# A change to a kernel

A Trainium2 kernel in raw Bass. Each change is traced through the code before it is run; then its result is given, and at the end why.

## The inputs

The reference program's inputs, by name, type and shape:

~~~text
x: float32 [2, 256, 512]
ctx_1024: float32 [2, 512, 128]
mask_SxS2_ff0: float32 [256, 512]
L0_attn_q_weight: float32 [512, 512]
L0_attn_q_scale: float32 [512]
L0_attn_k_weight: float32 [128, 512]
L0_attn_k_scale: float32 [128]
L0_attn_v_weight: float32 [128, 512]
L0_attn_v_scale: float32 [128]
L0_attn_o_weight: float32 [512, 512]
L0_attn_o_scale: float32 [512]
L0_ffn_qweight: int32 [8, 512, 16]
L0_ffn_lut4: float32 [512, 16]
L0_ffn_lut8: float32 [512, 256]
L0_ffn_bias: float32 [512]
~~~

## The kernel

This version passes the check below. Parts that the changes do not touch are left out, as marked.

~~~python
import itertools
import math
from contextlib import ExitStack
import concourse.bass as bass
from concourse import mybir
F32 = mybir.dt.float32
BF16 = mybir.dt.bfloat16
I32 = mybir.dt.int32
U8 = mybir.dt.uint8
ALU = mybir.AluOpType
ACT = mybir.ActivationFunctionType
AX = mybir.AxisListType
P = 128
B, S, D = 2, 256, 512
T2 = 512
H, G, HD = 32, 8, 16
R = H // G
N = B * S
NT = N // P
DT = D // P
QT = S // P
KV = G * HD
VW = 32
# ... lines 24 to 26 left out
KR = SLOTS * HD
# ... lines 28 to 30 left out
HT = P // HD
EPS = 1e-5
LOWEST = -3.4e38
HUGE = 1e6
# ... lines 35 to 41 left out
UNITS = 2 * B * G
SM_RING = 3
# ... lines 44 to 49 left out
T_RING = 2
A_RING = 3
Q_SENDS = ((0, 0, 1), (0, 1, 2), (0, 2, 4), (1, 0, 2), (1, 2, 4))
Q_FIRST = 3
# ... lines 54 to 62 left out
LAG = {"norm_x2": 0, "keep_x1": 0, "project_a": 0, "project_o": 0, "ffn": 0, "turn_x1": 0, "second_x1": 0, "third_x1": 0, "turn_o": 0, "turn_x2": 0, "turn_w": 0}
X1_PARTS = ("turn_x1", "second_x1", "third_x1")
Q_STEPS = 14
FIRST_LEAF = 7
# ... lines 67 to 73 stand in the diff
def batch(u):
    return u // G % B
def group(u):
    return u % G
def key_tiles(u):
    return (T2 if layer(u) else S) // P
def first_chunk(u):
    return sum(key_tiles(v) for v in range(u))
def fills(u):
    return R * QT if layer(u) else R
def row_block(u, i):
    return i % R * QT + i // R
# ... lines 86 to 121 left out
def table_pace():
# ... lines 123 to 132 left out
    for u in range(UNITS):
        for k in range(key_tiles(u)):
# ... lines 135 to 139 left out
            if done >= 0:
                whole = sum(step[0] == "leaf" for step in steps[:merges[done]])
                at, half = slots[whole - 1]
# ... lines 143 to 151 left out
def kernel_body(nc, x_tok, x_T, wq_T, wkv_T, wo_T, scales_in, v_scale, o_scale,
                ctx, ctx_T, mask, qweight, lut4, bias, out):
    SIDE = {c: [] for c in range(2 * first_chunk(UNITS) + 2)}
    def side_at(c, what, t, half=1):
        SIDE[2 * c + half].append((what, t))
    for b in range(B):
        for n, t in enumerate(range(b * QT, (b + 1) * QT)):
# ... lines 159 to 162 left out
            late = b < B - 1
# ... lines 164 to 166 left out
    LAST = 2 * first_chunk(UNITS) + 1
    SIDE[LAST].sort(key=lambda s: ("norm_x2", "turn_x2", "ffn").index(s[0]))
# ... lines 169 to 175 left out
    with ExitStack() as stack:
        def sb(name, shape, dt=F32):
            return stack.enter_context(nc.sbuf_tensor(name, shape, dt))
        def sem(name):
            return stack.enter_context(nc.semaphore(name))
        ident = sb("ident", [P, P])
        ones = sb("ones", [P, P])
        xT = sb("xT", [P, DT, N])
        wqT = sb("wqT", [P, DT, D])
        wkvT = sb("wkvT", [P, DT, 2 * KV])
        woT = sb("woT", [P, DT, D])
        x = sb("x", [P, NT, D])
        O = sb("O", [P, NT, D])
        QA = sb("QA", [P, B, HT, DT, S], BF16)
        KA1 = sb("KA1", [P, G, N], BF16)
        KA2 = sb("KA2", [P, G, B * T2], BF16)
        V1 = sb("V1", [P, NT, G, VW])
        V2 = sb("V2", [P, B * T2 // P, G, VW])
        SM = sb("SM", [P, SM_RING, R * QT, T2])
# ... lines 195 to 202 left out
        vo_scales = maskq[:].rearrange("p q t -> p (q t)")[:, 0:KV + D]
# ... lines 204 to 210 left out
        biasb = sb("biasb", [P, D])
        oT = sb("oT", [P, DT, P])
        tmp2 = sb("tmp2", [P, D])
        parts = sb("parts", [P, 3, DT, S], BF16)
        minus = sb("minus", [P, P], BF16)
        tmp = sb("tmp", [P, D])
        bound = sb("bound", [P, 6])
        fits = sb("fits", [P, 3], I32)
        limit = sb("limit", [P, 6])
# ... lines 220 to 225 stand in the diff
        def free(slot, start, size):
            return SM[:, slot].rearrange("p a t -> p (a t)")[:, start:start + size]
        wq_raw = free(0, 0, DT * D).rearrange("p (i o) -> p i o", i=DT)
        wkv_raw = free(0, DT * D, DT * 2 * KV).rearrange("p (i o) -> p i o", i=DT)
        abs_q = free(0, DT * (D + 2 * KV), D)
        abs_kv = free(0, DT * (D + 2 * KV) + D, 2 * KV)
        wo_raw = free(1, 0, DT * D).rearrange("p (i o) -> p i o", i=DT)
        cT = free(1, DT * D, B * T2)
        cN = free(1, DT * D + B * T2, B * T2)
        qf = (free(2, 0, DT * S).rearrange("p (o n) -> p o n", o=DT), SM[:, 2, DT:2 * DT, S:T2])
        kf = free(2, 2 * T2, N)
        abs_o = SM[:, 2, DT + 1:DT + 1 + D // S, 0:S]
        sv = free(2, 3 * T2, KV)
        identb = free(2, 3 * T2 + KV, P // 2).bitcast(BF16)
        mxb = free(2, 3 * T2 + KV + P // 2, QT * P).bitcast(BF16).rearrange("p (a q n) -> p a q n", a=2, q=QT)
        so = tmp[:]
        B_COL = 8
        q_parts = [flat[:, 0:3 * DT * S].rearrange("p (s o n) -> p s o n", s=3, o=DT)
                   for flat in (O[:].rearrange("p t d -> p (t d)").bitcast(BF16), x[:].rearrange("p t d -> p (t d)").bitcast(BF16))]
        k_parts = V2[:].rearrange("p a g v -> p (a g v)").bitcast(BF16)[:, 0:3 * N].rearrange("p (s n) -> p s n", s=3)
        c_parts = free(0, 0, DT * D).bitcast(BF16)[:, 0:3 * B * T2].rearrange("p (s n) -> p s n", s=3)
        bit = masks[:].rearrange("p o c w b -> p o c (w b)").bitcast(U8).rearrange("p o c (w b k) -> p o c w k b", w=WORDS, k=4)
        OT = wkvT[:, 0, :]
        x2T = wkvT[:, 1:3, :].rearrange("p a (b n) -> p (a b) n", n=P)
        w_low = xT
        def place(n, o):
            return w_low[:, o] if n < 0 else wqT[:, n] if n < DT else leaf[:, n - DT]
        def x1_part(what, t):
            return parts[:, X1_PARTS.index(what), :, t % QT * P:(t % QT + 1) * P]
        def by_dim(row):
            return row.rearrange("p (o d h) -> p o h d", o=DT, d=HD)
        def inputs(row):
            return row.rearrange("p (w k b) -> p w k b", w=WORDS, k=4)
        w_lowT = wqT
        PT = stack.enter_context(nc.psum_tensor("PT", [P, T_RING, 512], F32))
        PA = stack.enter_context(nc.psum_tensor("PA", [P, A_RING, 512], F32))
        PO = stack.enter_context(nc.psum_tensor("PO", [P, 512], F32))
        maxima_rows = [PO[VW * j:VW * j + MX_PARTS, S:2 * S].bitcast(BF16).rearrange("p (r n) -> p r n", r=2) for j in range(2)]
        PM = stack.enter_context(nc.psum_tensor("PM", [P, 512], F32))
        PS = stack.enter_context(nc.psum_tensor("PS", [P, 512], F32))
        Q_BANKS = (PT[:, 0, :], PT[:, 1, :], PO[:], PS[:])
# ... lines 267 to 272 stand in the diff
        ld_x = [sem(f"ld_x{b}") for b in range(B)]
        ld_wq_first = sem("ld_wq_first")
        ld_wq_rest = sem("ld_wq_rest")
# ... lines 276 to 278 left out
        ld_wo = sem("ld_wo")
# ... lines 280 to 283 left out
        const_ready = sem("const_ready")
# ... lines 285 to 293 left out
        signs = sem("signs")
# ... lines 295 to 299 left out
        q_ready = sem("q_ready")
        q_out = sem("q_out")
        v_out = sem("v_out")
# ... lines 303 to 308 left out
        qa_ready = [sem(f"qa_ready{n}") for n in range(len(Q_SENDS))]
        ka1_ready = [sem(f"ka1_ready{b}") for b in range(B)]
# ... lines 311 to 316 left out
        pv_done = sem("pv_done")
        po_free = sem("po_free")
        pm_full = sem("pm_full")
        pm_free = sem("pm_free")
# ... lines 321 to 323 left out
        x1_kept = sem("x1_kept")
        x2_ready = sem("x2_ready")
        qa2_first = [sem(f"qa2_first{b}") for b in range(B)]
# ... lines 327 to 332 stand in the diff
        def send_q(eng, n):
            b, o0, o1 = Q_SENDS[n]
            eng.wait_ge(q_split, 2 + n + (n >= K_LATE))
            for s in range(SLOTS):
                dma_tile(eng, QA[s * HD:(s + 1) * HD, b, :, o0:o1, :], q_parts[b][:, Q_PART[s], o0:o1, :], qa_ready[n])
        @block.sync
        def _(sp):
# ... lines 340 to 342 left out
            dma_tile(sp, xT[:, :, 0:S], x_rows[:, :, 0:S], ld_x[0])
            dma_tile(sp, wq_raw[:, :, 0:P], wq_rows[:, :, 0:P], ld_wq_first)
            dma_tile(sp, xT[:, :, S:N], x_rows[:, :, S:N], ld_x[1])
# ... lines 346 to 363 left out
            sp.wait_ge(c_split, B * T2 // C_COLS)
# ... lines 365 to 370 left out
            for b in range(B):
                sp.wait_ge(ps_free, PS_USE[(X1_PARTS[-1], QT * (b + 1) - 1)] + 1)
                sp.wait_ge(a_full, first_fill(G * (b + 1)))
                sp.wait_ge(t_full, 2 * first_chunk(G * (b + 1)))
                rows_of_x1(b, 0, EARLY * R * HD // P, qa2_first[b])
                rows_of_x1(b, EARLY * R * HD // P, DT, qa2_rest[b])
            for t in range(NT):
                sp.wait_ge(y_ready, t + 1)
                dma_tile(sp, out[t * P:(t + 1) * P, :], O[:, t, :], y_sent)
            sp.wait_ge(y_sent, 16 * NT)
        @block.gpsimd
        def _(pool):
            own = [0]
            def link(ins):
                own[0] += 1
                ins.then_inc(pool_own, 1)
                pool.wait_ge(pool_own, own[0])
            nc.gpsimd.memset(ones[:], 1.0)
            link(nc.gpsimd.memset(ident[:], 0.0))
            nc.gpsimd.affine_select(out=ident[:], in_=ident[:], compare_op=ALU.not_equal, fill=1.0, base=0,
                                    pattern=[[-1, P]], channel_multiplier=1).then_inc(const_ready, 1)
            link(nc.gpsimd.memset(V1[:], 0.0))
            nc.gpsimd.memset(V1[:, :, :, HD:HD + 1], 1.0).then_inc(const_ready, 1)
            pool.wait_ge(const_ready, 2)
            nc.gpsimd.memset(KA1[KR:KRM], -1.0).then_inc(const_ready, 1)
            pool.wait_ge(const_ready, 3)
            link(nc.gpsimd.memset(mxb, 0.0))
            nc.gpsimd.tensor_copy(identb, ident[:]).then_inc(const_ready, 1)
            nc.gpsimd.tensor_scalar(minus[:], ident[:], -(HD ** 0.5), None, ALU.mult).then_inc(const_ready, 1)
# ... lines 400 to 410 left out
            def split_context():
                pool.wait_ge(signs, 5)
                link(nc.gpsimd.tensor_tensor(wo_raw[:, 0:2], wo_raw[:, 0:2], wo_raw[:, 2:4], ALU.add))
                yield
                nc.gpsimd.tensor_tensor(abs_o, wo_raw[:, 0].rearrange("p (a o) -> p a o", o=S),
                                        wo_raw[:, 1].rearrange("p (a o) -> p a o", o=S), ALU.add).then_inc(wo_sums, 1)
# ... lines 417 to 419 left out
                pool.wait_ge(signs, 3)
                for n in range(0, B * T2, C_COLS):
                    cols = slice(n, n + C_COLS)
# ... lines 423 to 426 left out
                    nc.gpsimd.tensor_tensor(c_parts[:, 2, cols], cT[:, cols], c_parts[:, 1, cols], ALU.subtract).then_inc(c_split, 1)
# ... lines 428 to 433 left out
                nc.gpsimd.tensor_copy(V2[:, :, :, 0:HD], cN.rearrange("p (t g d) -> p t g d", g=G, d=HD)).then_inc(v2_ready, 1)
                yield
                pool.wait_ge(signs, 5)
                pool.wait_ge(scales, 5)
                for i in range(DT):
                    nc.gpsimd.tensor_tensor(woT[:, i, :], woT[:, i, :], so, ALU.mult).then_inc(wo_scaled, 1)
                    yield
            def clamp(o, n, where, merges_before):
                row = place(where, o)
                clamped[0] += 1
                if clamped[0] > POOL_LEAVES:
                    pool.wait_ge(leaf_signed, clamped[0] - POOL_LEAVES)
                else:
# ... lines 447 to 453 stand in the diff
                                                 ALU.mult, ALU.add))
                nc.gpsimd.tensor_scalar(row, row, clamp_high[:, o, n:n + 1], clamp_low[:, o, n:n + 1],
                                        ALU.min, ALU.max).then_inc(leaf_ready, 1)
            clamped = [0]
            leaves_left = iter(FILLS_LOW)
            def shift(u):
                for i in range(R * QT):
                    pool.wait_ge(sm_ready, first_fill(u) + i + 1)
                    n = row_block(u, i)
                    row = SM[:, u % SM_RING, n, :]
                    nc.gpsimd.tensor_scalar(row, row, -1.0, mx[:, u % MX_RING, n:n + 1], ALU.mult, ALU.add).then_inc(sub_done, 1)
# ... lines 465 to 479 left out
        def _(act):
            own = [0]
            def link(ins):
                own[0] += 1
                ins.then_inc(act_own, 1)
                act.wait_ge(act_own, own[0])
# ... lines 486 to 490 left out
            nc.scalar.activation(wkvT[:], wkv_raw, ACT.Sign).then_inc(signs, 1)
            act.wait_ge(ld_wq_first, 16)
            nc.scalar.activation(wqT[:, :, 0:P], wq_raw[:, :, 0:P], ACT.Sign).then_inc(signs, 1)
            def unload_k(b):
                act.wait_ge(q_ready, 1 + 2 * b)
                act.wait_ge(scales, 1)
                nc.scalar.activation(k_parts[:, 0, b * S:(b + 1) * S], PA[:, b, 0:S], ACT.Copy, scale=wsum[:, DT:DT + 1])
                nc.scalar.activation(kf[:, b * S:(b + 1) * S], PA[:, b, 0:S], ACT.Copy, scale=wsum[:, DT:DT + 1]).then_inc(q_out, 1)
            def unload_q(b, o, ready):
                act.wait_ge(q_ready, ready)
                act.wait_ge(scales, 3 if b or o else 2)
                nc.scalar.activation(q_parts[b][:, 0, o], q_psum(b, o), ACT.Copy, scale=wsum[:, o:o + 1])
                nc.scalar.activation(qf[b][:, o], q_psum(b, o), ACT.Copy, scale=wsum[:, o:o + 1]).then_inc(q_out, 1)
            unload_k(0)
            act.wait_ge(ld_wq_rest, 16)
            nc.scalar.activation(wqT[:, :, P:D], wq_raw[:, :, P:D], ACT.Sign).then_inc(signs, 1)
# ... lines 507 to 520 stand in the diff
                    act.wait_ge(pv_done, c - PT_RING + 1)
                for j in range(2):
                    act.wait_ge(t_full, 2 * c + j + 1)
                    nc.scalar.activation(PTs[:, c % PT_RING, j * 512:(j + 1) * 512], PT[:, (2 * c + j) % T_RING, :],
                                         ACT.Exp, scale=-1.0 if layer(u) else 1.0).then_inc(exp_done, 1)
                    if j == 0:
                        for what, t in SIDE[2 * c]:
# ... lines 528 to 535 left out
            def unload(u):
                act.wait_ge(pv_done, first_chunk(u + 1))
                if u >= 1:
                    act.wait_ge(pm_full, u)
                nc.scalar.activation(OT, PO[:, 0:S], ACT.Copy).then_inc(po_free, 1)
            def side(what, t):
                if what == "keep_x1":
                    act.wait_ge(x1_ready, t + 1)
                    nc.scalar.activation(x[:, t].rearrange("p (o h d) -> p o h d", o=DT, d=HD), by_dim(O[:, t]), ACT.Copy).then_inc(x1_kept, 1)
# ... lines 545 to 547 left out
                turned = ps_bank(what, t).rearrange("p (o n) -> p o n", o=DT)
                if what in ("turn_o", "turn_x2"):
                    nc.scalar.activation(oT2[t % 2], turned, ACT.Copy).then_inc(ps_free, 1)
                if what in X1_PARTS:
# ... lines 552 to 554 left out
                    nc.scalar.activation(x1_part(what, t), turned, ACT.Copy, scale=HD ** -0.5).then_inc(ps_free, 1)
                if what == "turn_w":
                    nc.scalar.activation(w_lowT[:, :, t * P:(t + 1) * P], turned, ACT.Copy).then_inc(ps_free, 1)
            def fill(o, n, where, merges_before):
                if merges_before:
                    act.wait_ge(merged, merges_before)
                nc.scalar.activation(inputs(place(where, o)), bit[:, o, 0], ACT.Identity, scale=clamp_scale[:, o, n:n + 1],
# ... lines 562 to 565 left out
            for u in range(UNITS):
                for k in range(key_tiles(u)):
                    exps(u, k)
                    if u == 0 and k == 0:
                        rows(1)
                    if k == 1 and u + ROWS_AHEAD < L1:
# ... lines 572 to 580 stand in the diff
                        fill(*next(fills_left))
            unload(UNITS - 1)
            for what, t in SIDE[LAST]:
                side(what, t)
        @block.vector
        def _(dve):
            own = [0]
            def link(ins):
                own[0] += 1
                ins.then_inc(dve_own, 1)
                dve.wait_ge(dve_own, own[0])
            def step(ins):
                own[0] += 1
                ins.then_inc(dve_own, 1)
                value = own[0]
                yield
                dve.wait_ge(dve_own, value)
# ... lines 598 to 605 left out
            def scale(total, given, extra, out_):
                link(vec.tensor_scalar(out_, total, 1.0 / D, 1e-8, ALU.mult, ALU.max))
                return vec.scalar_tensor_tensor(out=out_, in0=out_, scalar=extra, in1=given, op0=ALU.mult, op1=ALU.mult)
            dve.wait_ge(ld_scl, 16)
            dve.wait_ge(sums_ready, 1)
            scale(PM[:, DT:DT + 1], scl[:, DT:DT + 1], 1.0, wsum[:, DT:DT + 1]).then_inc(scales, 1)
# ... lines 612 to 614 left out
            vec.tensor_reduce(bound[:, 1:2], abs_q[:, 0:P], AX.X, ALU.add).then_inc(abs_ready, 1)
            def split(src, dst, done):
                yield from step(vec.tensor_tensor(src, src, dst[0], ALU.subtract))
                yield from step(vec.tensor_copy(dst[1], src))
                yield vec.tensor_tensor(dst[2], src, dst[1], ALU.subtract).then_inc(done, 1)
            guards = [0]
            def guard(flag, infinity, *rows, firsts=()):
                def step(ins):
                    guards[0] += 1
                    ins.then_inc(guarded, 1)
                    dve.wait_ge(guarded, guards[0])
                before = guards[0]
                with dve.If_eq(flag, 0):
                    low = guard_tmp[:, 0]
                    high = guard_tmp[:, 1]
                    for row, *first in zip(rows, firsts) if firsts else [(row,) for row in rows]:
                        if len(row.shape) == 3:
                            low, high = (guard_tmp[:, i].rearrange("p (g d) -> p g d", g=G) for i in range(2))
                        step(vec.tensor_scalar(high, row, 0.0, infinity, ALU.max, ALU.min))
                        step(vec.tensor_scalar(low, row, 0.0, -infinity, ALU.min, ALU.max))
                        step(vec.tensor_tensor(low, low, high, ALU.add))
                        step(vec.tensor_scalar(high, row, 0.0, 0.0, ALU.mult, ALU.is_equal))
                        step(vec.copy_predicated(low, high.bitcast(I32), row))
                        step(vec.tensor_copy(row, low))
                        for rounded in first:
                            step(vec.tensor_copy(rounded, low))
                with dve.If_ne(flag, 0):
                    vec.tensor_copy(guard_tmp[0:1, 0, 0:1], ident[0:1, 0:1]).then_inc(guarded, guards[0] - before)
                dve.wait_ge(guarded, guards[0])
            def columns(rows):
                return [rows[:, o, n:n + P] for o in range(rows.shape[1]) for n in range(0, rows.shape[2], P)]
            def finish(steps):
                for _ in steps:
                    pass
            def split_q(n):
                b, o0, o1 = Q_SENDS[n]
                dve.wait_ge(q_out, 2 + b * DT + o1 if n else 2)
                guard(qkv_fits if n else first_fits, HUGE * HD ** -0.5, *columns(qf[b][:, o0:o1]), firsts=columns(q_parts[b][:, 0, o0:o1]))
                return split(qf[b][:, o0:o1], [q_parts[b][:, s, o0:o1] for s in range(3)], q_split)
# ... lines 654 to 665 left out
            scale(PM[:, 0:1], scl[:, 0:1], HD ** -0.5, wsum[:, 0:1]).then_inc(scales, 1)
            link(vec.tensor_scalar(all_w, w_first, w_kv, all_scl, ALU.add, ALU.mult))
            link(vec.tensor_scalar(fits[:, 0:1], all_w, x_first, SAFE / D, ALU.mult, ALU.is_lt))
            first_fits, qkv_fits, o_fits = dve.alloc_register("first_fits"), dve.alloc_register("qkv_fits"), dve.alloc_register("o_fits")
            dve.reg_load(first_fits, fits[0:1, 0:1])
            dve.wait_ge(const_ready, 1)
# ... lines 672 to 674 left out
            link(vec.tensor_reduce(abs_q[:, P:D], wq_raw[:, :, P:D].rearrange("p i o -> p o i"), AX.X, ALU.add, apply_absolute_value=True))
            dve.wait_ge(ld_x[1], 16)
            vec.tensor_reduce(bound[:, 4:5], xT[:, :, S:N], AX.XY, ALU.max, apply_absolute_value=True)
            vec.tensor_reduce(bound[:, 5:6], abs_q[:, P:D], AX.X, ALU.add).then_inc(abs_ready, 1)
            dve.wait_ge(ld_scales, 16 * 2)
            link(vec.tensor_reduce(all_s, vo_scales[:, 0:KV], AX.X, ALU.add, apply_absolute_value=True))
            dve.wait_ge(sums_ready, 3)
            plus_one(4, 6)
            scale(PM[:, 1:DT], scl[:, 1:DT], HD ** -0.5, wsum[:, 1:DT]).then_inc(scales, 1)
            link(vec.tensor_scalar(all_w, w_first, w_kv, w_rest, ALU.add, ALU.add))
            link(vec.tensor_tensor(all_s, all_s, all_scl, ALU.add))
            link(vec.tensor_scalar(all_x, x_first, x_rest, all_s, ALU.add, ALU.mult))
            link(vec.scalar_tensor_tensor(out=most, in0=all_w, scalar=float(D), in1=all_x, op0=ALU.mult, op1=ALU.mult))
# ... lines 688 to 702 stand in the diff
                link(vec.tensor_reduce(all_s, so, AX.X, ALU.add, apply_absolute_value=True))
                link(vec.tensor_scalar(all_s, all_s, 1.0, float(D), ALU.add, ALU.mult))
                link(vec.tensor_tensor(most, most, all_s, ALU.mult))
                vec.tensor_scalar(fits[:, 2:3], most, SAFE, None, ALU.is_lt).then_inc(scales, 2)
                dve.wait_ge(scales, 5)
                dve.reg_load(o_fits, fits[0:1, 2:3])
            def weights():
                yield from split_k(1)
                for n in range(Q_FIRST, len(Q_SENDS)):
                    yield from split_q(n)
                dve.wait_ge(ld_planes, 16)
                for b in range(8):
                    ins = vec.tensor_scalar(masks[:, :, :, :, b], planes[:], b, 0x01010101,
                                            ALU.logical_shift_right, ALU.bitwise_and)
                    if b == 7:
                        ins.then_inc(masks_ready, 1)
                    if b % 2:
                        yield
# ... lines 721 to 724 left out
                vec.tensor_tensor(clamp_high[:], even, odd, ALU.max)
                vec.tensor_tensor(clamp_low[:], even, odd, ALU.min)
                link(vec.tensor_tensor(clamp_bias[:], odd, even, ALU.is_ge))
                link(vec.tensor_scalar(clamp_bias[:], clamp_bias[:], -2.0 * CLAMP, CLAMP, ALU.mult, ALU.add))
                vec.tensor_scalar(clamp_scale[:], clamp_bias[:], -2.0, None, ALU.mult).then_inc(clamps, 1)
                yield
                dve.wait_ge(clamps, 1)
                leaves = 0
                for kind, o, n, into, *source in STEPS_LOW:
                    if kind == "leaf":
                        leaves += 1
                    else:
# ... lines 737 to 739 left out
                        yield
                        dve.wait_ge(merged, merges[0])
            merges = [0]
            def maxima(u, i):
# ... lines 744 to 747 left out
                if layer(u):
                    if u >= L1 + SM_RING:
                        dve.wait_ge(t_full, 2 * first_chunk(u - SM_RING + 1))
# ... lines 751 to 758 left out
                    vec.tensor_tensor_reduce(SM[:, u % SM_RING, n, :], PA[:, f % A_RING, :], maskq[:, n % QT, :], 1.0, LOWEST,
                                             ALU.add, ALU.max, mx[:, u % MX_RING, n:n + 1]).then_inc(sm_ready, 1)
# ... lines 761 to 766 left out
            def normalise(u):
                if u == 0:
                    for n in range(Q_FIRST):
# ... lines 770 to 773 left out
                pm = PM[:, 0:QT * P].rearrange("p (q r v) -> p q r v", q=QT, r=R)
                ready = step(vec.reciprocal(rsum[:], pm[:, :, :, HD:HD + 1]))
                next(ready)
                tick()
                next(ready, None)
                t = batch(u) * QT
# ... lines 780 to 793 stand in the diff
                yield from step(vec.tensor_scalar(guess.bitcast(I32), v.bitcast(I32), 1, None, ALU.logical_shift_right))
                yield from step(vec.tensor_scalar(y.bitcast(I32), guess.bitcast(I32), -1.0, float(ROOT_GUESS), ALU.mult, ALU.add))
                for scaled in ROOT_SCALES:
                    if n == 1:
                        yield from step(vec.scalar_tensor_tensor(out=t1, in0=y, scalar=v, in1=y, op0=ALU.mult, op1=ALU.mult))
                    else:
                        yield from step(vec.tensor_tensor(t1, y, v, ALU.mult))
                        yield from step(vec.tensor_tensor(t1, t1, y, ALU.mult))
                    yield from step(vec.scalar_tensor_tensor(out=y, in0=t1, scalar=-3.0 * scaled ** 2, in1=y, op0=ALU.add, op1=ALU.mult))
                for i in range(n):
                    given = src[i] if len(dst[i].shape) == 2 else src[i].rearrange("p (o h d) -> p o h d", o=DT, d=HD)
                    vec.tensor_scalar(dst[i], given, mv[:, i, 0:1], y[:, i:i + 1], ALU.subtract, ALU.mult).then_inc(ready, 1)
                yield
                dve.wait_ge(ready, t + n)
            def side(what, t):
                if what == "project_o":
# ... lines 810 to 812 left out
                    guard(o_fits, HUGE, *columns(PS[:].rearrange("p (a n) -> p a n", a=1)))
                    vec.tensor_tensor(tmp[:], PS[:], x[:, t], ALU.add).then_inc(ps_free, 1)
                    yield
                    dve.wait_ge(ps_free, PS_USE[(what, t)] + 1)
                    yield from layernorm([tmp[:]], [by_dim(O[:, t])], x1_ready, t)
                if what == "norm_x2":
                    dve.wait_ge(pm_free, B * G + (t // QT + 1) * G)
                    if t < NT - QT:
# ... lines 821 to 832 stand in the diff
                    vec.tensor_tensor(tmp[:], tmp[:], ps_bank(what, t), ALU.add).then_inc(ps_free, 1)
                    yield
                    dve.wait_ge(ps_free, PS_USE[(what, t)] + 1)
                    yield from layernorm([tmp[:]], [O[:, t]], y_ready, t)
            def between():
                for c in sorted(SIDE):
                    for what, t in SIDE[c]:
                        while now[0] < c // 2 + LAG[what]:
                            yield "early"
                        yield from side(what, t)
            def tick():
                next(rest, None)
            work = weights()
            now = [-1]
            rest = between()
# ... lines 848 to 856 stand in the diff
                    output_scales()
                for k in range(key_tiles(u)):
# ... lines 859 to 864 stand in the diff
                    for n in range(max(steps, PACE[first_chunk(u) + k])):
                        if n < PACE[first_chunk(u) + k]:
                            next(work, None)
                        if n < steps:
# ... lines 869 to 874 stand in the diff
                pass
        @block.tensor
        def _(pe):
            mm = nc.tensor.matmul
            def sums(cols, total, n, ready):
                pe.wait_ge(abs_ready, ready)
                if n == 1:
                    last = mm(cols, total, ones[:, 0:1], start=True, stop=True)
                else:
                    last = mm(cols, ones[:], total, start=True, stop=True)
                return last
            pe.wait_ge(const_ready, 1)
            for _ in range(WARM[0]):
                mm(PT[:, 0, 0:P], ones[:], ident[:], start=True, stop=True)
            def project_k(b):
                pe.wait_ge(ld_x[b], 16)
# ... lines 891 to 907 stand in the diff
            sums(PM[:, P:P + KV], abs_kv[:, KV:2 * KV], KV, 1).then_inc(sums_ready, 1)
            pe.wait_ge(scales, 1)
            sums(PM[:, 0:1], abs_q[:, 0:P], 1, 2)
            mm(PM[:, B_COL:B_COL + 4], ones[:], bound[:, 0:4], start=True, stop=True).then_inc(sums_ready, 1)
            pe.wait_ge(signs, 2)
            project_q(0, 0)
            project_k(1)
            pe.wait_ge(signs, 3)
            pe.wait_ge(q_out, 2)
            for o in range(1, DT):
                project_q(0, o)
# ... lines 919 to 921 left out
            mm(PM[:, B_COL + 4:B_COL + 6], ones[:], bound[:, 4:6], start=True, stop=True).then_inc(sums_ready, 1)
            project_q(1, 0)
            project_q(1, 1)
            def scores(u, i):
# ... lines 926 to 942 left out
                if layer(u):
                    h, q = g * R + row_block(u, i) // QT, row_block(u, i) % QT
                    last = mm(PA[:, f % A_RING, :], QA[0:KR, b, h % HT, h // HT, q * P:(q + 1) * P], KA2[0:KR, g, b * T2:(b + 1) * T2], start=True, stop=True)
                else:
                    for q in range(QT):
                        last = mm(PA[:, f % A_RING, q * S:(q + 1) * S], QA[0:KR, b, (g * R + i) % HT, g * R // HT, q * P:(q + 1) * P],
                                  KA1[0:KR, g, b * S:(b + 1) * S], start=True, stop=True)
                last.then_inc(a_full, 1)
            def turn_maxima(u):
                pe.wait_ge(mx_split, u + 1)
                if u == 0:
                    pe.wait_ge(q_out, 2 + DT + 2)
                    pe.wait_ge(const_ready, 4)
                else:
                    pe.wait_ge(rows_out, 2 * u)
                for r in range(R):
                    for q in range(QT):
                        last = nc.tensor.transpose(maxima_rows[r // 2][:, r % 2, q * P:(q + 1) * P],
                                                   mxb[:, u % 2, q, r:r + (MX_PARTS - 1) * R + 1:R], identb,
                                                   tile_position=(0, VW * (r // 2)))
                last.then_inc(rows_full, 1)
            def direct(u, k, j):
# ... lines 965 to 973 left out
                mm(PT[:, n % T_RING, :], KA1[0:KRM, g, b * S + k * P:b * S + (k + 1) * P],
                   QA[0:KRM, b, g * R % HT + 2 * j:g * R % HT + 2 * j + 2, g * R // HT, :], start=True, stop=True).then_inc(t_full, 1)
            def turn(u, k, j):
# ... lines 977 to 979 left out
                for i in range(4 * j, 4 * j + 4):
                    if k == 0:
                        pe.wait_ge(sub_done, R * QT * (u - L1) + i // QT + (i % QT) * R + 1)
                    last = nc.tensor.transpose(PT[:, n % T_RING, (i % 4) * P:(i % 4 + 1) * P],
                                               SM[:, u % SM_RING, i, k * P:(k + 1) * P], ident[:])
                last.then_inc(t_full, 1)
            def product(u, k):
# ... lines 987 to 992 left out
                V = V2 if layer(u) else V1
                if u == B * G and k == 0:
                    pe.wait_ge(v2_ready, 1)
                for r in range(R):
                    last = mm(PO[VW * r:VW * (r + 1), 0:S], V[:, batch(u) * key_tiles(u) + k, group(u), :],
                              PTs[:, c % PT_RING, r * S:(r + 1) * S], start=(k == 0), stop=(k == key_tiles(u) - 1),
                              tile_position=(0, VW * r))
                last.then_inc(pv_done, 1)
            def warm(bank, times):
                for _ in range(times):
                    mm(bank[:, 0:P], ones[:], ident[:], start=True, stop=True)
# ... lines 1004 to 1007 left out
                    pe.wait_ge(scales, 5)
                else:
                    pe.wait_ge(ps_free, n)
            def turn_unit(u):
                pe.wait_ge(po_free, u + 1)
                if u == 0:
                    pe.wait_ge(v_out, NT)
                else:
                    pe.wait_ge(pm_free, u)
                for q in range(QT):
                    last = nc.tensor.transpose(PM[:, q * P:(q + 1) * P], OT[:, q * P:(q + 1) * P], ident[:])
                last.then_inc(pm_full, 1)
            def side(what, t):
                if what in ("norm_x2", "keep_x1"):
                    return
                tile = oT if t % 2 == 0 else x2T
                if what == "project_a":
# ... lines 1025 to 1027 left out
                    for i in range(DT // 2):
                        mm(PS[:], tile[:, i, :], woT[:, i, :], start=(i == 0), stop=False)
                    return
                if what == "project_o":
                    for i in range(DT // 2, DT):
                        last = mm(PS[:], tile[:, i, :], woT[:, i, :], start=False, stop=(i == DT - 1))
                    last.then_inc(ps_full, 1)
                    return
                n = PS_USE[(what, t)]
                if what == "turn_o":
                    pe.wait_ge(pm_free, (t // QT + 1) * G)
                if what == "turn_x1":
                    pe.wait_ge(x1_ready, t + 1)
                if what == "turn_x2":
                    pe.wait_ge(x2_ready, t + 1)
                if what == "turn_w":
                    pe.wait_ge(merged, (LUT // 2 - 1) * DT)
                if what in X1_PARTS[1:]:
                    pe.wait_ge(const_ready, 5)
# ... lines 1047 to 1054 stand in the diff
                    last = mm(bank.rearrange("p (o n) -> p o n", o=DT), minus[:], x1_part(X1_PARTS[X1_PARTS.index(what) - 1], t),
                              start=False, stop=True, skip_group_check=True)
                elif what == "turn_x1":
                    for i in range(DT):
                        last = mm(bank[:, i * P:(i + 1) * P], O[:, t, i * P:(i + 1) * P], ident[:],
                                  start=(i == 0), stop=(i == DT - 1), is_transpose=True)
                else:
                    src = {"turn_o": O, "turn_x2": x, "turn_w": w_low}[what]
                    for i in range(DT):
                        last = nc.tensor.transpose(bank[:, i * P:(i + 1) * P], src[:, t, i * P:(i + 1) * P], ident[:])
# ... lines 1065 to 1071 stand in the diff
            for u in range(UNITS):
                ahead = upcoming(u)
                for k in range(key_tiles(u)):
                    due = ahead[k * len(ahead) // key_tiles(u):(k + 1) * len(ahead) // key_tiles(u)]
                    for j in range(2):
# ... lines 1077 to 1082 left out
                        if j == 0:
                            for what, t in SIDE[2 * (first_chunk(u) + k)]:
# ... lines 1085 to 1087 left out
                        product(u, k - 1)
                    elif k == 0 and u >= 1:
                        product(u - 1, key_tiles(u - 1) - 2)
# ... lines 1091 to 1099 stand in the diff
                        mm(PS[:], ones[:], abs_o, start=True, stop=True).then_inc(sums_ready, 1)
                    if k == 1 and u >= 1:
                        turn_unit(u - 1)
                    if k == 1 and u + ROWS_AHEAD < L1:
                        turn_maxima(u + ROWS_AHEAD)
                    for what, t in SIDE[2 * (first_chunk(u) + k) + 1]:
                        side(what, t)
            product(UNITS - 1, key_tiles(UNITS - 1) - 2)
            product(UNITS - 1, key_tiles(UNITS - 1) - 1)
            turn_unit(UNITS - 1)
            pe.wait_ge(exp_done, 2 * first_chunk(UNITS))
            warm(PT[:, 0], WARM[1])
            for what, t in SIDE[LAST]:
# ... lines 1113 to 1143 left out
~~~

## The check

Each version is built for the chip and then run in the instruction-level simulator with its race detector on. The run must end, and the outputs must be finite and agree with the reference within bounds. A version can fail by a data race, a semaphore race, a deadlock, NaN or inf, wrong values, a read of memory that it has not written, or a refusal by the build. The simulator fills memory that was never written with NaN and refuses most reads of bytes that still belong to an earlier tile.

## Change 1, to the kernel above

~~~diff
--- before.py
+++ after.py
@@ -67,7 +67,7 @@
 POOL_UNITS = range(FIRST_LEAF, L1 - 2)
 POOL_LEAVES = 2 * len(POOL_UNITS)
 CLAMP = 2.0 ** 125
-WARM = (28, 28)
+WARM = (17, 18)
 C_COLS = 256
 def layer(u):
     return u // (B * G)
@@ -220,6 +220,7 @@
         product_of = sb("product_of", [P, 4])
         guard_tmp = sb("guard_tmp", [P, 2, P])
         stats = sb("stats", [P, QT, 6])
+        late_stats = sb("late_stats", [P, QT, 2, 6])
         mv = sb("mv", [P, QT, 2])
         var = sb("var", [P, QT])
         root = sb("root", [P, 3, QT])
@@ -267,6 +268,8 @@
         def q_psum(b, o):
             return Q_BANKS[2 * b + o // 2][:, (o % 2) * S:(o % 2 + 1) * S]
         LAST_BANKS = {("turn_x2", NT - 1): PA[:, 0], ("ffn", NT - 2): PA[:, 1], ("ffn", NT - 1): PT[:, 0]}
+        def half_bank(t, half):
+            return PA[:, 1 + half, 0:S] if t == NT - QT else PT[:, half, 0:S]
         def ps_bank(what, t):
             return LAST_BANKS.get((what, t), PS[:])
         ld_planes = sem("ld_planes")
@@ -327,6 +330,7 @@
         qa2_rest = [sem(f"qa2_rest{b}") for b in range(B)]
         y_ready = sem("y_ready")
         y_sent = sem("y_sent")
+        ffn_half = sem("ffn_half")
         block = stack.enter_context(nc.Block())
         def dma_tile(eng, dst, src, s):
             eng.dma_start(dst, src).then_inc(s, 16)
@@ -447,7 +451,7 @@
                     if clamped[0] == 1:
                         pool.wait_ge(clamps, 1)
                         pool.wait_ge(masks_ready, 1)
-                        pool.wait_ge(q_ready, 3 + B * DT)
+                        pool.wait_ge(q_ready, 4 + B * DT)
                     if merges_before:
                         pool.wait_ge(merged, merges_before)
                     link(nc.gpsimd.tensor_scalar(inputs(row), bit[:, o, 0], clamp_scale[:, o, n:n + 1], clamp_bias[:, o, n:n + 1],
@@ -507,14 +511,13 @@
             unload_q(0, 0, 2)
             unload_k(1)
             send_q(act, 0)
+            act.wait_ge(ld_wo, 16)
+            link(nc.scalar.activation(woT[:], wo_raw, ACT.Sign))
             unload_q(0, 1, 4)
             unload_q(0, 2, 6)
             unload_q(0, 3, 6)
             unload_q(1, 0, 8)
             unload_q(1, 1, 8)
-            act.wait_ge(ld_wo, 16)
-            link(nc.scalar.activation(woT[:], wo_raw, ACT.Sign))
-            nc.scalar.activation(wo_raw, wo_raw, ACT.Abs).then_inc(signs, 2)
             def exps(u, k):
                 c = first_chunk(u) + k
                 if c >= PT_RING:
@@ -572,9 +575,11 @@
                         rows(u + ROWS_AHEAD)
                     if k == 0 and u >= 1:
                         unload(u - 1)
-                    if (u, k) == (1, 0):
-                        unload_q(1, 2, 3 + B * DT)
-                        unload_q(1, 3, 3 + B * DT)
+                    if (u, k) == (0, 0):
+                        nc.scalar.activation(wo_raw, wo_raw, ACT.Abs).then_inc(signs, 2)
+                    if (u, k) == (3, 1):
+                        unload_q(1, 2, 4 + B * DT)
+                        unload_q(1, 3, 4 + B * DT)
                     for what, t in SIDE[2 * (first_chunk(u) + k) + 1]:
                         side(what, t)
                     for _ in range(FILL_PACE.get(first_chunk(u) + k, 0)):
@@ -688,15 +693,16 @@
             link(vec.tensor_scalar(fits[:, 1:2], most, SAFE, None, ALU.is_lt))
             dve.reg_load(qkv_fits, fits[0:1, 1:2])
             finish(split_q(1))
-            def values():
-                link(scale(PM[:, P:P + KV], vo_scales[:, 0:KV], 1.0, sv))
-                dve.wait_ge(const_ready, 2)
-                dve.wait_ge(q_ready, 9)
-                for t in range(NT):
+            def values(b):
+                if b == 0:
+                    link(scale(PM[:, P:P + KV], vo_scales[:, 0:KV], 1.0, sv))
+                    dve.wait_ge(const_ready, 2)
+                dve.wait_ge(q_ready, 9 + b)
+                for t in range(b * QT, (b + 1) * QT):
                     vec.tensor_tensor(V1[:, t, :, 0:HD], PS[:, t * KV:(t + 1) * KV].rearrange("p (g d) -> p g d", g=G),
                                       sv.rearrange("p (g d) -> p g d", g=G), ALU.mult).then_inc(v_out, 1)
-                dve.wait_ge(v_out, NT)
-                guard(qkv_fits, HUGE, *[V1[:, t, :, 0:HD] for t in range(NT)])
+                dve.wait_ge(v_out, (b + 1) * QT)
+                guard(qkv_fits, HUGE, *[V1[:, t, :, 0:HD] for t in range(b * QT, (b + 1) * QT)])
             def output_scales():
                 dve.wait_ge(sums_ready, 4)
                 link(scale(PS[:], vo_scales[:, KV:KV + D], 1.0, so))
@@ -780,14 +786,24 @@
                 vec.tensor_tensor(
                     O[:, t:t + QT, group(u) * R * HD:(group(u) + 1) * R * HD].rearrange("p q (r d) -> p q r d", r=R),
                     pm[:, :, :, 0:HD], rsum[:].broadcast_to([P, QT, R, HD]), ALU.mult).then_inc(pm_free, 1)
-            def layernorm(src, dst, ready, t):
+            late = [woT[:, i, :] for i in range(2 * QT)]
+            def late_sums(first, end):
+                t = NT - QT
+                for i in range(QT):
+                    ins = vec.tensor_tensor(late[i][:, first:end], O[:, t + i, first:end], x[:, t + i, first:end], ALU.add)
+                yield from step(ins)
+                for i in range(QT):
+                    ins = vec.bn_stats(late_stats[:, i, int(first > 0)], late[i][:, first:end])
+                yield from step(ins)
+            def layernorm(src, dst, ready, t, partial=None):
                 n = len(src)
+                if partial is None:
+                    for i in range(n):
+                        ins = vec.bn_stats(stats[:, i], src[i])
+                        if i == n - 1:
+                            yield from step(ins)
                 for i in range(n):
-                    ins = vec.bn_stats(stats[:, i], src[i])
-                    if i == n - 1:
-                        yield from step(ins)
-                for i in range(n):
-                    ins = vec.bn_aggr(mv[:, i], stats[:, i])
+                    ins = vec.bn_aggr(mv[:, i], stats[:, i] if partial is None else partial[:, i].rearrange("p a b -> p (a b)"))
                 yield from step(ins)
                 v, y, guess, t1 = var[:, 0:n], root[:, 0, 0:n], root[:, 1, 0:n], root[:, 2, 0:n]
                 yield from step(vec.tensor_scalar(v, mv[:, 0:n, 1], EPS, None, ALU.add))
@@ -821,12 +837,22 @@
                         yield from step(vec.tensor_tensor(tmp[:], O[:, t], x[:, t], ALU.add))
                         yield from layernorm([tmp[:]], [x[:, t]], x2_ready, t)
                     elif t == NT - QT:
-                        sums_ = [tmp[:], tmp2[:]]
+                        yield from late_sums(D - R * HD, D)
+                        yield from layernorm([late[i] for i in range(QT)], [x[:, t + i] for i in range(QT)], x2_ready, t, late_stats)
                         for i in range(QT):
-                            ins = vec.tensor_tensor(sums_[i], O[:, t + i], x[:, t + i], ALU.add)
+                            ins = vec.tensor_tensor(late[QT + i], x[:, t + i], biasb[:], ALU.add)
                         yield from step(ins)
-                        yield from layernorm(sums_, [x[:, t + i] for i in range(QT)], x2_ready, t)
-                if what == "ffn":
+                if what == "ffn" and t >= NT - QT:
+                    n = t - (NT - QT)
+                    row = late[QT + n]
+                    for half in range(2):
+                        cols = slice(half * S, (half + 1) * S)
+                        dve.wait_ge(ffn_half, 2 * n + half + 1)
+                        yield from step(vec.tensor_tensor(row[:, cols], row[:, cols], half_bank(t, half), ALU.add))
+                        ins = vec.bn_stats(late_stats[:, 0, half], row[:, cols])
+                    yield from step(ins)
+                    yield from layernorm([row], [O[:, t]], y_ready, t, late_stats)
+                elif what == "ffn":
                     dve.wait_ge(x2_ready, t + 1)
                     yield from step(vec.tensor_tensor(tmp[:], x[:, t], biasb[:], ALU.add))
                     dve.wait_ge(ps_full, PS_USE[(what, t)] + 1)
@@ -848,9 +874,9 @@
             for i in range(fills(0)):
                 maxima(0, i)
             finish(split_q(2))
-            values()
             for i in range(fills(1)):
                 maxima(1, i)
+            values(0)
             for u in range(UNITS):
                 ahead = upcoming(u)
                 if u == 5:
@@ -859,6 +885,8 @@
                     for v, i in ahead[k * len(ahead) // key_tiles(u):(k + 1) * len(ahead) // key_tiles(u)]:
                         maxima(v, i)
                     now[0] = first_chunk(u) + k
+                    if now[0] == 3:
+                        values(1)
                     if k == key_tiles(u) - 1 - layer(u) and u >= 1:
                         normalise(u - 1)
                     steps = FEWER_STEPS.get(u, STEPS[layer(u)])
@@ -869,6 +897,10 @@
                             tick()
                     for _ in range(EXTRA.get(first_chunk(u) + k, 0)):
                         tick()
+            for what, t in SIDE[LAST]:
+                if what == "norm_x2" and t == NT - QT:
+                    dve.wait_ge(pm_free, UNITS - 1)
+                    finish(late_sums(0, D - R * HD))
             normalise(UNITS - 1)
             now[0] = first_chunk(UNITS)
             for _ in rest:
@@ -891,17 +923,27 @@
                 for i in range(DT):
                     last = mm(PA[:, b, 0:S], wkvT[:, i, 0:KV], xT[:, i, b * S:(b + 1) * S], start=(i == 0), stop=(i == DT - 1))
                 last.then_inc(q_ready, 1)
-            def project_q(b, o):
-                for i in range(DT):
+            def project_q(b, o, tiles=range(DT)):
+                for i in tiles:
                     last = mm(q_psum(b, o), wqT[:, i, o * P:(o + 1) * P], xT[:, i, b * S:(b + 1) * S],
                               start=(i == 0), stop=(i == DT - 1))
-                last.then_inc(q_ready, 1)
-            def project_v():
-                for t in range(NT):
-                    for i in range(DT):
-                        last = mm(PS[:, t * KV:(t + 1) * KV], xT[:, i, t * P:(t + 1) * P], wkvT[:, i, KV:2 * KV],
-                                  start=(i == 0), stop=(i == DT - 1))
-                last.then_inc(q_ready, 1)
+                if DT - 1 in tiles:
+                    last.then_inc(q_ready, 1)
+            def project_v(t):
+                for i in range(DT):
+                    last = mm(PS[:, t * KV:(t + 1) * KV], xT[:, i, t * P:(t + 1) * P], wkvT[:, i, KV:2 * KV],
+                              start=(i == 0), stop=(i == DT - 1))
+                if t % QT == QT - 1:
+                    last.then_inc(q_ready, 1)
+            def later(c):
+                if c in (1, 2):
+                    if c == 1:
+                        pe.wait_ge(v_out, QT)
+                    project_v(QT + c - 1)
+                if 3 <= c <= 6:
+                    if c == 3:
+                        pe.wait_ge(v_out, NT)
+                    project_q(1, 2 + (c - 3) // 2, range((c - 3) % 2 * 2, (c - 3) % 2 * 2 + 2))
             pe.wait_ge(signs, 1)
             project_k(0)
             sums(PM[:, DT:DT + 1], abs_kv[:, 0:KV], 1, 1)
@@ -1047,8 +1089,14 @@
                 ps_claim(what, t, n)
                 bank = ps_bank(what, t)
                 if what == "ffn":
-                    turned = ("turn_x2", t if t < NT - QT else NT - 1)
+                    turned = ("turn_x2", t)
                     pe.wait_ge(ps_free, max(PS_USE[turned], PS_USE[("turn_w", DT - 1)]) + 1)
+                    if t >= NT - QT:
+                        for half in range(2):
+                            for i in range(DT):
+                                last = mm(half_bank(t, half), tile[:, i, :], w_lowT[:, i, half * S:(half + 1) * S], start=(i == 0), stop=(i == DT - 1))
+                            last.then_inc(ffn_half, 1)
+                        return
                     for i in range(DT):
                         last = mm(bank, tile[:, i, :], w_lowT[:, i, :], start=(i == 0), stop=(i == DT - 1))
                 elif what in X1_PARTS[1:]:
@@ -1065,7 +1113,8 @@
                 last.then_inc(ps_full, 1)
             for i in range(fills(0)):
                 scores(0, i)
-            project_v()
+            for t in range(QT):
+                project_v(t)
             turn_maxima(0)
             for i in range(fills(1)):
                 scores(1, i)
@@ -1091,9 +1140,7 @@
                         product(u - 1, key_tiles(u - 1) - 1)
                     if u == 0 and k == 0:
                         turn_maxima(1)
-                    if u == 0:
-                        pe.wait_ge(v_out, NT)
-                        project_q(1, 2 + k)
+                    later(first_chunk(u) + k)
                     if u == 4 and k == 0:
                         pe.wait_ge(q_out, 2 + B * DT)
                         pe.wait_ge(wo_sums, 1)
~~~

### Trace

1. Hunks in order.
- `WARM` becomes (17, 18). `late_stats` is added at [P, QT, 2, 6], 96 bytes per partition.
- `half_bank` maps t=2 to PA banks 1 and 2, and t=3 to PT banks 0 and 1, 256 columns each. Semaphore `ffn_half` is new.
- The first Pool clamp waits `q_ready` 12, formerly 11.
- ACT: Sign of `woT` moves earlier, Abs of `wo_raw` moves to (0,0), and `unload_q(1,2)` and `(1,3)` move from (1,0) to (3,1).
- DVE: `values(b)` is split, with `values(0)` after maxima of unit 1 and `values(1)` at chunk 3.
- `late` aliases `woT`. `late_sums`, `layernorm(partial)` and the ffn halves for t=2,3 are new.
- PE: `project_q` takes tiles, `project_v(t)` is per tile, `later(c)` is new, and the last ffn is halved.

2. `q_ready` count: k(0)=1, q(0,0)=2, k(1)=3, q(0,1..3)=4,5,6, q(1,0)=7, q(1,1)=8. `project_v(0)` and `project_v(1)` give 9, `project_v(2)` and `project_v(3)` give 10 (chunks 1, 2). q(1,2) gives 11 after chunk 4, and q(1,3) gives 12 after chunk 6. `values(b)` waits 9 and 10, and ACT and Pool wait 12. The numbers agree.

3. PS bank. Does PE write PS while DVE reads it? `project_v(2)` at chunk 1 follows `pe.wait_ge(v_out, QT)`, reached after both PS reads of `values(0)`. `project_q(1,2)` at chunk 3 follows `v_out` 4. Each `start=True` clears the bank's bits only after the preceding group has finished, since q(1,2) closes at chunk 4 and q(1,3) opens at chunk 5. Per the Trainium skill's PSUM page only bits are cleared, so finished data stays. The next printed PS matmul, the `abs_o` sum at u=4, waits `q_out` 10. Closed.

4. Does `product(0,0)` read V1 before `values(0)` has written it? Printed order at chunk 1 is the j loop, `product(0,0)`, then `later(1)`, so the new wait comes too late for it. With A_RING = 3 and four fills per unit, the scores of unit 2 are f=8..11. All four are due at chunk 0, and f=11 reuses the bank that maxima f=8 drains. Maxima f=8 stands behind `values(0)` and its guard on DVE. If the left-out head of `scores` waits for that bank, as a three-bank ring needs, the order holds. Tiles 2 and 3 of V1 belong to units 8 onward, behind `v_out` 4.

5. `values(1)` at chunk 3 waits `q_ready` 10, which PE gives at chunk 2. PE at chunk 3 waits `v_out` 4 only after its due scores, and DVE needs no more than those before `values(1)`. `turn_unit(0)` follows. No cycle. `sv` in SM slot 2, row 3, overlaps neither qf, kf nor `abs_o`. The PM sums that `values(0)` reads are overwritten first by `turn_unit(0)`, behind `v_out` 4.

6. `wo_raw` Abs comes after the linked Sign of the same bytes, and still raises `signs` from 3 to 5. Pool waits 5 before touching `wo_raw`. SM slot 1 is needed first by unit 16. The wait on `ld_wo` now precedes `unload_q(0,1)`. Whether that load is issued behind a q send is in left-out lines.

7. Late unload of q(1,2), q(1,3). `weights()` runs `split_k(1)`, `split_q(3)`, `split_q(4)`. Each split has three yields, so call 7 waits `q_out` 2+4+4 = 10. ACT raises `q_out` to 10 at (3,1), chunk 7, after `rows(u + ROWS_AHEAD)`. Units 0 and 1 are turned separately, so ROWS_AHEAD is 2 and this is `rows(5)`. That needs `turn_maxima(5)`, hence the maxima of unit 5, whose second half DVE takes at chunk 5 before its work calls. A cycle would arise if call 7 fell before those maxima. Calls per chunk come from `PACE`, whose computation is left out. By count, units 8 onward need the split before their scores near chunk 12, so call 7 at chunk 7 or 8 fits both bounds. This stays the open risk.

8. Do fills overwrite xT or wqT while PE still projects? Pool waits `q_ready` 12. Clamps come from DVE only after `split_q(4)`, which has seen `q_out` 10, so any writer behind `clamps` is behind the projections. PE's chunk 8 wait for `q_out` 10 is met by ACT at chunk 7.

9. `late` on woT. The last readers of the weights in woT are `project_a` and `project_o` on PE. DVE adds their PS result before producing x1, and layer 1 of batch 1 needs x1, so all reads precede the end of the loop. `late_sums(0, 448)` reads O columns of groups 0..6, units 24..30. `normalise(30)` ran at u=31, k=2, giving `pm_free` 31 = UNITS-1. The remaining 64 columns are group 7, summed in the side after the wait for 32. `x[:, 2:4]` was written by `keep_x1`, and DVE overwrites O for batch 1 only after that copy if the left-out head of `normalise` waits `x1_kept`.

10. `late_stats`: entry 0 covers 448 columns and entry 1 covers 64, each as 6 numbers. `bn_aggr` takes 12. It gives the right variance if it weights by the stored counts; the Trainium skill does not say. A 6-number record per row already holds more than one group for it to merge. For ffn both halves are 256. The half-0 stats have finished before aggregation, because the later `step` waits stand behind them on the in-order DVE. Rewriting entry 0 for t=3 follows the previous layernorm's waits.

11. `late[2]`, `late[3]` hold x2 + bias, written after `layernorm` has waited `x2_ready`. The ffn at DVE waits `ffn_half` 1,2 for t=2 and 3,4 for t=3; PE raises exactly four in that order. Halves lie in different banks, so DVE reading one never meets PE writing the other. Both operands are legal, with one PSUM input.

12. Are those banks free? Last fill f=191 uses PA bank 2; `turn` of unit 31 waited `sub_done`, which follows `sm_ready`. PT banks are behind `exp_done` of all chunks. PA 0 holds turn_x2(3), separate.

13. Does the loss of `ps_free` and `ps_full` from the last two ffn stall anything? They are last in LAST's sort. The `ps_claim` head is left out, but it receives `what, t`, and the old banks in `LAST_BANKS` needed no PS wait. `turned` = ("turn_x2", t): turn_x2(2) claims PS after all earlier frees, ACT then frees 2 and 3 in FIFO order, so each count names its own transpose. DVE waits no `ps_free` there.

14. Weighing. The printed lines show no fault. The riskiest new access is PE's `product(0,0)` read of V1, held by f=11's wait on a maxima behind `values(0)`. The main remaining doubt is a deadlock through `PACE` at `split_q(4)`, then one through `ps_claim`. The forecast is a pass.

Verdict before the run: it passes the check (chance of passing: 71 in 100).

### Result

The version failed with a data race.

~~~text
RaceCondition: Single-core race (core 0)
WRITE(wkvT) without proper synchronization with prior op READ(wkvT) which is PE instruction #144, but this WRITE is only synchronized with PE instructions through #143.
Prior Instruction I-3549 :  PE Matmult out=[dt.float32@PS_set+384:[[512, 128], [1, 128]]] in=[dt.float32@wkvT_set+128:[[1024, 128], [1, 128]], dt.float32@xT_set+384:[[2048, 128], [1, 128]]] start_tensor_calc=True stop_tensor_calc=False tile_size=(128, 128) tile_position=(0, 0) 
Current Instruction I-782 : ACT Activation wait:S[pv_done]>=2 out=[dt.float32@wkvT_set:[[1024, 128], [1, 256]]] in=[dt.float32@PO_set:[[512, 128], [1, 256]], 0, 1, 0] func=ActivationFunctionType.Copy  update:S[po_free]++1
~~~

## Trying a fix

The message pairs an ACT write of `wkvT` columns 0 to 255, the `OT` copy in `unload(0)`, with a PE read at `wkvT+128`. That read is the first matmul of `project_v(3)`: `xT+384` is token tile 3, and `PS+384` is its output. It is PE instruction #144. The ACT copy waits only `pv_done` 2, which covers PE through #143. Since `OT` is `wkvT[:, 0, :]`, the i=0 weights are the bytes at stake. At chunk 2 PE runs `product(0, 1)`, then `later(2)` with `project_v(3)`. The line `later(first_chunk(u) + k)` put this read behind the product; formerly all V projections preceded the unit loop. The copy must wait for `q_ready` 10, raised by the last matmul of `project_v(3)`. Waiting in `unload` keeps the late projection. `project_v(2)` is covered by the same wait, and the late `project_q` calls read no `wkvT`.

~~~diff
--- before.py
+++ after.py
@@ -541,4 +541,6 @@
                 if u >= 1:
                     act.wait_ge(pm_full, u)
+                else:
+                    act.wait_ge(q_ready, 10)
                 nc.scalar.activation(OT, PO[:, 0:S], ACT.Copy).then_inc(po_free, 1)
             def side(what, t):
~~~

`q_ready` 10 completes every V projection before the first write of `OT`; later unloads follow on the same engine. Later increments of `q_ready` come from PE after the counted ones. PE reaches `later(2)` without needing `unload(0)`, since `turn_unit(0)` stands at chunk 3, so the wait should close no cycle. The remaining risk is a second fault this one hid: a deadlock around `split_q(4)` or in the late ffn halves, both resting partly on left-out lines. Chance of passing: 73 in 100.

The patched version passed the check.

The pass confirms that `act.wait_ge(q_ready, 10)` orders the copy after the moved reads and closes no cycle; the patched version was not run on a chip. It cures the fault and keeps the late projections. The cause's "must wait for `q_ready` 10" is too strong: calling `later(...)` ahead of the two product calls would also put the reads behind `pv_done`, though no run tested that.

## Why change 1 failed

The deciding rule is in the message: a write needs proper synchronization, such as a wait, that covers another engine's earlier read of the same bytes. Before the change all of `project_v` preceded every product, so the wait on `pv_done` covered it too. The engines are independent processors by the Trainium skill's architecture page, so a chip may read unloaded outputs as V weights. How often the short window is hit is not known.

The trace in hindsight. Step 3 asked only about PS when it followed the moved `project_v`, and step 5 only about `sv` and PM. Neither took the matmul's other operands, `wkvT` and `xT`, and asked who overwrites them later. Step 8 asked that for `xT` and `wqT`, but not for `wkvT`.

The printed alias `OT = wkvT[:, 0, :]`, `unload` with its single `pv_done` wait at u=0, and `later(...)` standing after the product calls would have shown the race. Step 14's "The printed lines show no fault" is therefore false. It named V1, `PACE` and `ps_claim` as the risks, and none of them is what the message reports; the patched version passed with all three untouched.

Step 4 also misplaced `product(0, 0)`. The branch `elif k == 0 and u >= 1` holds both `product(u - 1, key_tiles(u - 1) - 2)` and `product(u - 1, key_tiles(u - 1) - 1)`, so for a unit of two key tiles both products run at the next unit's first chunk. A further `product(0, 0)` at chunk 1 would break the count that `unload` waits for. It therefore runs at chunk 2, behind the `pe.wait_ge(v_out, QT)` of `later(1)`, which orders the V1 read after the `tensor_tensor` writes of `values(0)`. It does not order the read after the guard: where the flag is 0, `guard` rewrites V1 after `v_out` has been raised and signals only `guarded`. For those writes the order still needs a wait such as that of f=11 in steps 4 and 14, whose code is left out.

Step 7's later bound is loose as well. Call 7 begins `split_q(4)`, which covers o = 2 and 3 of batch 1, and by the printed index `g * R // HT` these are read only from unit 12 on, not from unit 8.

Step 2's counts and step 9's `pm_free` arithmetic stand on recount.

To carry over. When reads are moved later, list every operand they read, expand each buffer's aliases, and check that the first later writer of those bytes is ordered after the last moved read. A wait for an increment raised by that read, or by something ordered after it, does this; a wait that is met by an instruction now issued before the read does not.
